# A change to a kernel

A Trainium2 kernel in raw Bass. Each change is traced through the code before it is run; then its result is given, and at the end why.

## The inputs

From the reference program:

~~~python
kernel_name = 'mk_gnn_resnorm_d2_gnn_r32_3a46ba'
~~~

The reference program's inputs, by name, type and shape:

~~~text
x: float32 [50000, 160]
src: int32 [25000]
dst: int32 [25000]
edge_attr_16: float32 [25000, 16]
edge_attr_4: float32 [25000, 4]
edge_attr_64: float32 [25000, 64]
node_vec1: float32 [50000, 1]
L0_gnn_lin1_ws: float32 [64, 64]
L0_gnn_lin1_wv: float32 [32, 32]
L0_gnn_fc_w1: float32 [64, 64]
L0_gnn_fc_w2: float32 [64, 224]
L0_gnn_sc_ws: float32 [64, 96]
L0_gnn_sc_wv: float32 [32, 32]
L0_gnn_lin2_ws: float32 [96, 96]
L0_gnn_lin2_wv: float32 [128, 32]
L1_gnn_Wfc1: float32 [16, 64]
L1_gnn_Wfc2: float32 [64, 192]
L1_gnn_Wsc0: float32 [64, 64]
L1_gnn_Wsc1: float32 [32, 32]
L1_gnn_Wl1_0: float32 [64, 64]
L1_gnn_Wl1_1: float32 [32, 32]
L1_gnn_Wl2_s: float32 [96, 64]
L1_gnn_Wl2_v: float32 [96, 32]
L1_gnn_Wa: float32 [96, 1]
~~~

## The kernel

This version passes the check below. Parts that the changes do not touch are left out, as marked.

~~~python
import math
import numpy as np
import concourse.bass as bass
from concourse import mybir
from contextlib import ExitStack
F32 = mybir.dt.float32
I32 = mybir.dt.int32
ALU = mybir.AluOpType
ACT = mybir.ActivationFunctionType
P = 128
N, E = 50000, 25000
S, V = 64, 32
D = S + 3 * V
M = S + 2 * V
PAIR = 2 * P
NP = -(-E // PAIR)
T = 4
GROUP = T * P
NG = -(-N // GROUP)
N_PAD = NG * GROUP
ROWS = N_PAD + PAIR
H = 64
EPS = 1e-5
WARM = [6, 6]
LAYERS = [
    dict(R=64, W=224, SO=96, SG=96, ROW=192, cross=True),
    dict(R=16, W=192, SO=65, SG=64, ROW=162, cross=False),
]
def wait_count(eng, sem, n):
    if not isinstance(n, int) or n > 0:
        eng.wait_ge(sem, n)
def run_stages(eng, base, count, depth, stages):
    assert (count - depth) % 4 == 0
    for k in range(base, base + depth):
        for lag, f in stages:
            if k - lag >= base:
                f(k - lag, k - lag - base, (k - lag) % 4)
    with eng.Fori(base + depth, base + count - 3, 4) as i:
        for r in range(4):
            for lag, f in stages:
                f(i + (r - lag), i + (r - lag - base), (base + depth + r - lag) % 4)
    for k in range(base + count, base + count + depth):
        for lag, f in stages:
            if k - lag < base + count:
                f(k - lag, k - lag - base, (k - lag) % 4)
def landed(j, turn, ring, per=16):
    return (j - turn) * (per // ring) + per
def stored(n, turn):
    return 16 * len(range(turn, n, 4))
def program(nc, A, out):
    ctx = ExitStack()
    with ctx:
        def sb(name, shape, dt=F32):
            return ctx.enter_context(nc.sbuf_tensor(name, shape, dt))
        def two(name, shape, dt=F32):
            return [sb(f"{name}{u}", shape, dt) for u in range(2)] * 2
        def four(name, shape, dt=F32):
            return [sb(f"{name}{u}", shape, dt) for u in range(4)]
        def sem(name):
            return ctx.enter_context(nc.semaphore(name))
        def sem2(name):
            return [sem(f"{name}{u}") for u in range(2)] * 2
        def sem4(name):
            return [sem(f"{name}{u}") for u in range(4)]
        def dram(name, shape):
            return nc.dram_tensor(name, shape, F32, kind="Internal").ap()
        x1_rows = dram("x1_rows", (N_PAD, D))
        table = [dram(f"table{l}", (ROWS, LAYERS[l]["ROW"])) for l in range(2)]
        ident = sb("ident", [P, P])
        fc1 = [sb("fc1_0", [P, 2 * H]), sb("fc1_1", [32, 2 * H])]
        fc2 = [sb(f"fc2_{l}", [P, LAYERS[l]["W"]]) for l in range(2)]
        lin1_m = [sb(f"lin1_m{l}", [M, M]) for l in range(2)]
        lin1_z = [sb(f"lin1_z{l}", [2 * V, 2 * V]) for l in range(2)]
        mapA = [sb(f"mapA{l}", [P, LAYERS[l]["SO"] + V]) for l in range(2)]
# ... lines 75 to 78 left out
        zeros = sb("zeros", [P, 16 * 192])
        earlier = sb("earlier", [P, PAIR])
# ... lines 81 to 90 left out
        a_all = sb("a_all", [P, NG, T])
# ... lines 92 to 97 left out
        hidT = two("hidT", [P, P])
# ... lines 99 to 105 left out
        sums = two("sums", [P, 2, 192])
# ... lines 107 to 114 left out
        xT = four("xT", [M, GROUP])
        zT = four("zT", [T * V, P])
        x1g = four("x1g", [P, T, D])
        x1z = two("x1z", [P, T, V])
        tab = four("tab", [P, T, 192])
        gate = two("gate", [P, T, 96])
        res = four("res", [P, T, D])
        stats = two("stats", [P, T, 6])
# ... lines 123 to 127 left out
        small = two("small", [P, T, 4])
        W1 = LAYERS[1]["ROW"]
        tab1 = [t_[:, :, :].rearrange("p t c -> p (t c)")[:, 0:T * W1].rearrange("p (t c) -> p t c", c=W1) for t_ in tab]
        ps = ctx.enter_context(nc.psum_tensor("ps", [P, 8 * 512], F32))
        def bank(b, n=512):
            return ps[:, b * 512:b * 512 + n]
        xgT_ps = bank(0, 384).rearrange("p (k e) -> p k e", k=3)
        hidT_ps = bank(1)[:, 384:512]
        h_ps = bank(1, 2 * D).rearrange("p (t c) -> p t c", t=2)
        w_ps = [ps[:, 1024:2048].rearrange("p (t c) -> p t c", t=2)[:, :, 0:L["W"]] for L in LAYERS]
        midT_ps = bank(4, 768).rearrange("p (k e) -> p k e", k=6)
        o_ps = [bank(6, 2 * (L["SO"] + 128)).rearrange("p (t c) -> p t c", t=2) for L in LAYERS]
        sum_ps = [bank(7, 2 * L["ROW"]).rearrange("p (t c) -> p t c", t=2) for L in LAYERS]
        n0_ps = [ps[:, u * 1024:(u + 1) * 1024].rearrange("p (b c) -> p b c", b=2)[:, :, 0:384]
                 .rearrange("p b (t c) -> p b t c", t=2) for u in range(2)]
        x0_ps = [bank(4 + 2 * u).rearrange("p (t c) -> p t c", t=T) for u in range(2)]
        z0_ps = [bank(5 + 2 * u, T * V).rearrange("p (t c) -> p t c", t=T) for u in range(2)]
        x1T_ps = [bank(2 * u) for u in range(2)]
        z1T_ps = [bank(2 * u + 1, P) for u in range(2)]
        n1_ps = [ps[:, (2 + u) * 1024:(3 + u) * 1024].rearrange("p (b c) -> p b c", b=2)[:, :, 0:2 * D]
                 .rearrange("p b (t c) -> p b t c", t=2) for u in range(2)]
        n0_ps, x0_ps, z0_ps, x1T_ps, z1T_ps, n1_ps = [b * 2 for b in (n0_ps, x0_ps, z0_ps, x1T_ps, z1T_ps, n1_ps)]
        s_w = sem("weights_loaded")
        s_all = sem("edge_arrays_loaded")
        s_fill = sem("weights_cleared")
# ... lines 153 to 162 left out
        s_sptick = sem("sp_waited")
        s_atick = sem("act_waited")
        s_dtick = sem("dve_waited")
        s_xz = sem("z_gathered_together")
# ... lines 167 to 172 left out
        s_wd = sem("edge_weights_done")
# ... lines 174 to 192 left out
        s_sumsb = sem("pair_sums_copied")
        s_nxT = sem4("turned_x_loaded")
        s_nx = sem4("node_inputs_loaded")
        s_z1 = sem("self_connection_added")
        s_nT = sem("nodes_turned")
        s_nTsb = sem("nodes_turned_copied")
        s_np = sem("self_connection_done")
        s_xb = sem("x_turned_back")
# ... lines 201 to 204 left out
        s_res = sem("residual_ready")
# ... lines 206 to 209 left out
        s_y = sem("y_ready")
        s_store = sem4("y_stored")
# ... lines 212 to 216 left out
        loads = []
        for l, (w1, w2, l1s, l1v, scs, scv) in enumerate([
                ("L0_gnn_fc_w1", "L0_gnn_fc_w2", "L0_gnn_lin1_ws", "L0_gnn_lin1_wv", "L0_gnn_sc_ws", "L0_gnn_sc_wv"),
                ("L1_gnn_Wfc1", "L1_gnn_Wfc2", "L1_gnn_Wl1_0", "L1_gnn_Wl1_1", "L1_gnn_Wsc0", "L1_gnn_Wsc1")]):
            R = LAYERS[l]["R"]
            for t in range(2):
                loads.append((fc1[l][t * R:(t + 1) * R, t * H:(t + 1) * H], A[w1]))
                loads.append((fc2[l][t * H:(t + 1) * H, :], A[w2]))
            SG = LAYERS[l]["SG"]
            loads.append((lin1_m[l][0:S, 0:S], A[l1s]))
            loads.append((self_m[l][0:S, 0:SG], A[scs]))
# ... lines 228 to 243 left out
        for l, w in ((0, wv), (1, wv1)):
            SO = LAYERS[l]["SO"]
# ... lines 246 to 250 left out
        scales = [
            (fc1[0][:, :], 1 / 8), (fc1[1][:, :], 1 / 4),
            (fc2[0][:, 0:160], 1 / 8), (fc2[0][:, 160:192], 1 / 8 / math.sqrt(3.0)),
            (fc2[0][:, 192:224], 1 / 8 / math.sqrt(2.0)),
            (fc2[1][:, 0:160], 1 / 8), (fc2[1][:, 160:192], 1 / 8 / math.sqrt(3.0)),
            (mapA[0][:, 0:96], i96 / 4), (mapA[0][:, 96:128], 1 / math.sqrt(128.0) / 4),
            (mapB[0][:, :], 1 / math.sqrt(128.0) / 4), (mapC[:, :], 1 / math.sqrt(128.0) / 4),
            (mapA[1][:, :], i96), (mapB[1][:, :], i96)]
        for l in range(2):
            SG = LAYERS[l]["SG"]
            v32 = 1 / math.sqrt(32.0)
            scales += [(lin1_m[l][:, 0:S], 1 / 8), (lin1_m[l][:, S:M], v32), (lin1_z[l][:, :], v32),
                       (self_m[l][:, 0:SG], 1 / 8), (self_m[l][:, SG:SG + 2 * V], v32), (self_z[l][:, :], v32)]
        cleared = [fc1[0], fc1[1], *lin1_m, *lin1_z, *self_m, *self_z,
                   mapA[0], mapA[1], mapB[0], mapB[1], mapC]
        block = ctx.enter_context(nc.Block())
        @block.sync
        def _(sp):
            sp.dma_start(dst_all[:, :], A["dst_col"]).then_inc(s_all, 16)
            sp.dma_start(attr_all[:, :, :].rearrange("p a b -> p (a b)"), A["attr6"]).then_inc(s_all, 16)
            sp.dma_start(a_all[:, :, :].rearrange("p g t -> p (g t)"), A["a_node"]).then_inc(s_all, 16)
            sp.wait_ge(s_fill, 1)
            for dst, src in loads:
                sp.dma_start(dst, src).then_inc(s_w, 16)
            for l in range(2):
                base = l * NP
                def load_src(j, m, u):
                    wait_count(sp, s_gather[u], landed(j - 4, u, 4, 32))
                    sp.dma_start(src_i[u][:, :], A["src_col"][bass.ds(m, 1)].rearrange("a p t -> p (a t)")).then_inc(s_src[u], 16)
                def load_attr(j, m, u):
                    wait_count(sp, s_hid, j - 3)
                    R2 = 2 * LAYERS[l]["R"]
                    sp.dma_start(attrT[u][0:R2, :], A[f"attrT{l}"][bass.ds(m, 1)].rearrange("a k e -> k (a e)")).then_inc(s_attr[u], 16)
                def load_dst_row(j, m, u):
                    wait_count(sp, s_same, j - 3)
                    sp.dma_start(dst_row[u][:, :], A["dst_row"][bass.ds(m, 1), :].partition_broadcast(P)).then_inc(s_drow[u], 16)
                def clear_table1(j, m, u):
                    sp.dma_start(table[1][bass.ds(m * GROUP, GROUP), :].rearrange("(p t) c -> p (t c)", t=T),
                                 zeros[:, 0:T * LAYERS[1]["ROW"]]).then_inc(s_zero[1], 16)
                assert NP == NG
                run_stages(sp, base, NP, 10, [(0, load_src), (0, load_attr), (4, load_dst_row)] + [(4, clear_table1)] * (l == 0))
                W = LAYERS[l]["ROW"]
                def load_turned(g, m, u):
                    wait_count(sp, s_xb, g - 3)
                    sp.dma_start(xT[u][:, :], A["xT"][bass.ds(m, 1)].rearrange("a k n -> k (a n)")).then_inc(s_nxT[u], 16)
                    sp.dma_start(zT[u][:, :], A["zT"][bass.ds(m, 1)].rearrange("a k n -> k (a n)")).then_inc(s_nxT[u], 16)
                def load_x1(g, m, u):
                    wait_count(sp, s_z1, g - 3 - NG)
                    sp.sem_inc(s_sptick, 1)
                    sp.dma_start(x1g[u][:, :, :].rearrange("p t c -> p (t c)"),
                                 x1_rows[bass.ds(m * GROUP, GROUP), :].rearrange("(p t) c -> p (t c)", t=T)).then_inc(s_nxT[u], 32)
                def load_table(g, m, u):
                    if isinstance(m, int) and m == 0:
                        for v in range(2):
                            sp.wait_ge(s_scat[v], (l + 1) * NP * 16)
                    wait_count(sp, s_res, g - 3)
                    sp.sem_inc(s_sptick, 1)
                    sp.dma_start(tab[u][:, :, :].rearrange("p t c -> p (t c)")[:, 0:T * W],
                                 table[l][bass.ds(m * GROUP, GROUP), :].rearrange("(p t) c -> p (t c)", t=T)).then_inc(s_nx[u], 16)
                if l == 0:
                    run_stages(sp, 0, NG, 10, [(0, load_turned), (2, load_table)])
                    sp.dma_start(table[1][N_PAD:ROWS, :].rearrange("(p t) c -> p (t c)", p=P),
                                 zeros[:, 0:2 * LAYERS[1]["ROW"]]).then_inc(s_zero[1], 16)
                else:
                    for u in range(4):
                        sp.wait_ge(s_store[u], stored(NG, u))
                    run_stages(sp, NG, NG, 10, [(0, load_x1), (2, load_table)])
            for u in range(4):
                sp.wait_ge(s_store[u], stored(2 * NG, u))
        @block.gpsimd
        def _(pool):
# ... lines 322 to 324 left out
            nc.gpsimd.memset(quarter[:, :], 0.25)
            nc.gpsimd.iota(spare_i[:, :, :], pattern=[[0, NP], [P, 2]], base=N_PAD, channel_multiplier=1).then_inc(s_step, 1)
            pool.wait_ge(s_step, 1)
            nc.gpsimd.affine_select(out=ident[:, :], in_=ident[:, :], compare_op=ALU.not_equal, fill=1.0,
# ... lines 329 to 332 left out
            for l in range(2):
# ... lines 334 to 344 left out
                def scatter(j, m, u):
# ... lines 346 to 351 left out
                    W = LAYERS[l]["ROW"]
# ... lines 353 to 390 left out
                def scale_gates(g, m, u):
                    pool.wait_ge(s_gate, g + 1)
                    a = a_all[:, bass.ds(m, 1), :].rearrange("p g t -> p (g t)").unsqueeze(2).to_broadcast([P, T, 96])
                    nc.gpsimd.tensor_tensor(gate[u][:, :, :], gate[u][:, :, :], a, ALU.mult).then_inc(s_scgate, 1)
# ... lines 395 to 399 left out
        def _(pe):
# ... lines 401 to 403 left out
            for l in range(2):
                L = LAYERS[l]
                SO, R2 = L["SO"], 2 * L["R"]
                def turn_x(j, m, u):
                    pe.wait_ge(s_gather[u], landed(j, u, 4, 32))
                    pe.wait_ge(s_xz, j + 1)
                    wait_count(pe, s_xgTsb, j)
                    for t in range(2):
                        turn(xgT_ps[:, t, :], xg[u][:, t, 0:M], ident[:, :])
                    turn(xgT_ps[0:2 * V, 2, :], xz[u][:, :, :], ident[:, :]).then_inc(s_xgT, 1)
                def hidden(j, m, u):
                    pe.wait_ge(s_attr[u], landed(j, u, 4))
                    wait_count(pe, s_hidsb, j)
                    mm(hidT_ps, fc1[l][0:R2, :], attrT[u][0:R2, :], start=True, stop=True).then_inc(s_hid, 1)
                def first_map(j, m, u):
                    pe.wait_ge(s_xgTsb, j + 1)
                    wait_count(pe, s_hs, j)
                    pe.wait_ge(s_hidsb, j + 1)
                    for t in range(2):
                        mm(h_ps[:, t, 0:M], xgT[u][:, t, :], lin1_m[l][:, :], start=True, stop=True)
                    mm(h_ps[:, :, M:D], xgT[u][0:2 * V, 2, :], lin1_z[l][:, :], start=True, stop=True).then_inc(s_h, 1)
                def edge_weights(j, m, u):
                    wait_count(pe, s_mid, j)
                    for t in range(2):
                        q = slice(t * H, (t + 1) * H)
                        last = mm(w_ps[l][:, t, :], hidT[u][q, :], fc2[l][q, :], start=True, stop=True)
                    last.then_inc(s_wd, 1)
                def turn_mid(j, m, u):
                    pe.wait_ge(s_mid, j + 1)
                    wait_count(pe, s_midTsb, j)
                    for c in range(2):
                        for t in range(2):
                            last = turn(midT_ps[:, 2 * c + t, :], mid[u][:, t, c * P:(c + 1) * P], ident[:, :])
                    if L["cross"]:
                        for t in range(2):
                            last = turn(midT_ps[0:96, 4 + t, :], mid[u][:, t, 256:352], ident[:, :])
                    last.then_inc(s_midT, 1)
                def second_map(j, m, u):
# ... lines 442 to 444 left out
                    for t in range(2):
# ... lines 446 to 449 left out
                        if L["cross"]:
                            last = mm(o_ps[l][:, t, SO:SO + 3 * V], midT[u][0:96, 4 + t, :], mapC[:, :], start=False,
                                      stop=True, skip_group_check=True)
                    last.then_inc(s_o, 1)
                def sum_pair(j, m, u):
                    pe.wait_ge(s_ms, j + 1)
                    pe.wait_ge(s_mv, j + 1)
                    pe.wait_ge(s_same, j + 1)
                    wait_count(pe, s_sumsb, j)
                    mm(sum_ps[l][:, 0, :], same0[u][:, :], msg[l][u][:, 0, :], start=True, stop=False)
                    mm(sum_ps[l][:, 0, :], same1[u][:, 0:P], msg[l][u][:, 1, :], start=False, stop=True)
                    mm(sum_ps[l][:, 1, :], same1[u][:, P:PAIR], msg[l][u][:, 1, :], start=True, stop=True).then_inc(s_sum, 1)
                if l == 1:
                    pe.wait_ge(s_res, NG)
                run_stages(pe, l * NP, NP, 10, [(1, first_map), (0, hidden), (1, edge_weights), (0, turn_x),
                                                (3, second_map), (2, turn_mid), (5, sum_pair)])
                def self_connection(o, z, u, w_m, w_z):
                    for t in range(T):
                        mm(o[:, t // 2, t % 2, 0:z], xT[u][:, t * P:(t + 1) * P], w_m[:, :], start=True, stop=True)
                    for b in range(2):
                        last = mm(o[:, b, :, z:z + V], zT[u][:, :], w_z[:, b * 2 * V:(b + 1) * 2 * V], start=True, stop=True)
                    last.then_inc(s_np, 1)
                def nodes0(g, m, u):
                    pe.wait_ge(s_nxT[u], landed(g, u, 4, 32))
                    wait_count(pe, s_added, g - 1)
                    self_connection(n0_ps[u], 160, u, self_m[0], self_z[0])
                def turn_back(g, m, u):
                    wait_count(pe, s_res, g - 1)
                    for t in range(T):
                        turn(x0_ps[u][:, t, :], xT[u][:, t * P:(t + 1) * P], ident[:, :])
                    turn(z0_ps[u].rearrange("p t c -> p (t c)"), zT[u][:, :], ident[:, :]).then_inc(s_xb, 1)
                def turn1(g, m, u):
                    pe.wait_ge(s_nxT[u], landed(g, u, 4, 32))
                    pe.wait_ge(s_xz, g + 1 + 2 * NP - NG)
                    wait_count(pe, s_nTsb, g - 1 - NG)
                    for t in range(T):
                        turn(x1T_ps[u][:, t * P:(t + 1) * P], x1g[u][:, t, 0:M], ident[:, :])
                    turn(z1T_ps[u], x1z[u][:, :, :], ident[:, :]).then_inc(s_nT, 1)
                def nodes1(g, m, u):
                    pe.wait_ge(s_nTsb, g + 1 - NG)
                    wait_count(pe, s_z1, g - 1 - NG)
                    self_connection(n1_ps[u], M, u, self_m[1], self_z[1])
                pe.wait_ge(s_sumsb, (l + 1) * NP)
                for _ in range(WARM[l]):
                    mm(ps[:, 0:512], ident[:, :], zeros[:, 0:512], start=True, stop=True)
                if l == 0:
                    run_stages(pe, 0, NG, 6, [(0, nodes0), (1, turn_back)])
                else:
                    run_stages(pe, NG, NG, 6, [(0, turn1), (1, nodes1)])
        @block.scalar
        def _(act):
            copy = nc.scalar.copy
            act.wait_ge(s_w, 16 * len(loads))
            W0 = LAYERS[0]["ROW"]
            for k in range(25):
                n = min(2048, ROWS - k * 2048)
                act.dma_start(table[0][k * 2048:k * 2048 + n, :].rearrange("(p r) c -> p (r c)", p=P),
                              zeros[:, 0:n // P * W0]).then_inc(s_zero[0], 16)
            for l in range(2):
                L = LAYERS[l]
                SO, W = L["SO"], L["ROW"]
                def copy_h(j, m, u):
                    act.wait_ge(s_h, j + 1)
                    if not (isinstance(j, int) and j == (l + 1) * NP - 1):
                        act.wait_ge(s_hid, j + 2)
                    wait_count(act, s_mid, j - 1)
                    copy(hs[u][:, :, 0:D], h_ps[:, :, :])
                    copy(hs[u][:, :, D:D + 2 * V], h_ps[:, :, S:S + 2 * V]).then_inc(s_hs, 1)
                def hidden_act(j, m, u):
                    act.wait_ge(s_hid, j + 1)
                    wait_count(act, s_wd, j - 1)
                    nc.scalar.activation(hidT[u][:, :], hidT_ps, ACT.Silu).then_inc(s_hidsb, 1)
                def copy_z(j, m, u):
                    act.wait_ge(s_gather[u], landed(j, u, 4, 32))
                    wait_count(act, s_xgT, j - 1)
                    copy(xz[u][:, :, :], xg[u][:, :, M:D]).then_inc(s_xz, 1)
                def copy_xT(j, m, u):
                    act.wait_ge(s_xgT, j + 1)
                    wait_count(act, s_h, j - 1)
                    copy(xgT[u][:, 0:2, :], xgT_ps[:, 0:2, :])
                    copy(xgT[u][0:2 * V, 2, :], xgT_ps[0:2 * V, 2, :]).then_inc(s_xgTsb, 1)
                def copy_message(j, m, u):
                    act.wait_ge(s_o, j + 1)
                    wait_count(act, s_sum, j - 1)
                    copy(msg[l][u][:, :, 0:SO], o_ps[l][:, :, 0:SO]).then_inc(s_ms, 1)
                def copy_midT(j, m, u):
                    act.wait_ge(s_midT, j + 1)
                    wait_count(act, s_o, j - 1)
                    last = copy(midT[u][:, 0:4, :], midT_ps[:, 0:4, :])
                    if L["cross"]:
                        last = copy(midT[u][0:96, 4:6, :], midT_ps[0:96, 4:6, :])
                    last.then_inc(s_midTsb, 1)
                def copy_sums(j, m, u):
                    act.wait_ge(s_sum, j + 1)
                    wait_count(act, s_scat[u], landed(j - 2, u % 2, 2, 32))
                    copy(sums[u][:, :, 0:W], sum_ps[l][:, :, :]).then_inc(s_sumsb, 1)
                run_stages(act, l * NP, NP, 10, [(0, copy_z), (1, copy_h), (0, hidden_act), (0, copy_xT),
                                                 (3, copy_message), (2, copy_midT), (5, copy_sums)])
                def gates(g, m, u):
                    act.wait_ge(s_added, g + 1)
                    wait_count(act, s_f, g - 1)
                    for t in range(T):
                        a = a_all[:, bass.ds(m, 1), t:t + 1].rearrange("p g t -> p (g t)")
                        last = nc.scalar.activation(gate[u][:, t, :], tab[u][:, t, 0:96], ACT.Sigmoid, scale=a)
                    last.then_inc(s_gate, 1)
                def copy_z1(g, m, u):
                    act.wait_ge(s_nxT[u], landed(g, u, 4, 32))
                    wait_count(act, s_nT, g - 1 - NG)
                    copy(x1z[u][:, :, :], x1g[u][:, :, M:D]).then_inc(s_xz, 1)
                def copy_nT(g, m, u):
                    act.wait_ge(s_nT, g + 1 - NG)
                    wait_count(act, s_np, g - 1)
                    copy(xT[u][:, :], x1T_ps[u])
                    copy(zT[u][:, :], z1T_ps[u]).then_inc(s_nTsb, 1)
                def normalise(g, m, u):
                    act.wait_ge(s_shift, g + 1)
                    wait_count(act, s_store[u], landed(g - 4, u, 4))
                    for t in range(T):
                        last = nc.scalar.activation(y[u][:, t, :], res[u][:, t, :], ACT.Identity,
                                                    scale=rstd[u][:, t:t + 1], bias=shift[u][:, t:t + 1])
                    last.then_inc(s_y, 1)
                def store(g, m, u):
                    act.wait_ge(s_y, g + 1)
                    act.sem_inc(s_atick, 1)
                    to = x1_rows if l == 0 else out
                    act.dma_start(to[bass.ds(m * GROUP, GROUP), :].rearrange("(p t) c -> p (t c)", t=T),
                                  y[u][:, :, :].rearrange("p t c -> p (t c)")).then_inc(s_store[u], 16)
                run_stages(act, l * NG, NG, 10, ([(0, gates)] if l == 0 else [(0, copy_z1), (1, copy_nT)]) + [(5, store), (4, normalise)])
        @block.vector
        def _(dve):
            tt, stt = nc.vector.tensor_tensor, nc.vector.scalar_tensor_tensor
            for w in cleared:
                nc.vector.memset(w[:, :], 0.0)
            for u in range(2):
                nc.vector.memset(msg[1][u][:, :, 161:162], 1.0)
            nc.vector.memset(zeros[:, :], 0.0).then_inc(s_fill, 1)
            dve.wait_ge(s_w, 16 * len(loads))
            dve.wait_ge(s_fill, 1)
            for w, f in scales:
# ... lines 589 to 596 left out
            def planes(ap):
                return ap.rearrange("p t (i c) -> p t i c", c=V)
            for l in range(2):
                L = LAYERS[l]
                SO = L["SO"]
                def scale_attr(j, m, u):
                    dve.wait_ge(s_gather[u], landed(j, u, 4, 32))
                    at = bass.ds(m * 2, 2)
                    a = xg[u][:, :, D:D + 1].to_broadcast([P, 2, 6])
                    tt(ea_all[:, at, :], attr_all[:, at, :], a, ALU.mult).then_inc(s_ea, 1)
# ... lines 607 to 613 left out
                    def comp(k):
                        return ea_all[:, bass.ds(m * 2, 2), k:k + 3].unsqueeze(3).to_broadcast([P, 2, 3, V])
                    def e0(t):
                        return ea_all[:, bass.ds(m * 2 + t, 1), 0:1].rearrange("p a b -> p (a b)")
# ... lines 618 to 642 left out
                def message_vectors(j, m, u):
                    dve.wait_ge(s_ms, j + 1)
                    wait_count(dve, s_sum, j - 1)
                    e1 = ea_all[:, bass.ds(m * 2, 2), 1:4].unsqueeze(3).to_broadcast([P, 2, 3, V])
                    p32 = o_ps[l][:, :, SO + 3 * V:SO + 4 * V].unsqueeze(2).to_broadcast([P, 2, 3, V])
                    tt(planes(pe1[u][:, :, :]), p32, e1, ALU.mult).then_inc(s_pe1, 1)
                def message_sum(j, m, u):
                    dve.wait_ge(s_pe1, j + 1)
                    tt(msg[l][u][:, :, SO:SO + 3 * V], pe1[u][:, :, :], o_ps[l][:, :, SO:SO + 3 * V], ALU.add).then_inc(s_mv, 1)
                def compare(j, m, u):
                    dve.wait_ge(s_drow[u], landed(j, u, 4))
                    wait_count(dve, s_sum, j - 1)
                    def dst(t):
                        return dst_f[:, bass.ds(m * 2 + t, 1)]
                    nc.vector.tensor_scalar(same0[u][:, :], dst_row[u][:, 0:P], dst(0), None, ALU.is_equal)
                    nc.vector.tensor_scalar(same1[u][:, :], dst_row[u][:, :], dst(1), None, ALU.is_equal).then_inc(s_same, 1)
# ... lines 659 to 666 left out
                def step_rows(j, m, u):
                    dve.wait_ge(s_later, j + 1)
                    tt(step[u][:, :], is_later[u][:, :], to_spare[:, bass.ds(m * 2, 2)], ALU.mult).then_inc(s_stepd, 1)
                def choose_rows(j, m, u):
                    wait_count(dve, s_scat[u], landed(j - 2, u % 2, 2, 32))
                    at = bass.ds(m * 2, 2)
                    if l == 0:
                        dve.wait_ge(s_stepd, j + 1)
                        tt(row_i[u][:, :], step[u][:, :], dst_f[:, at], ALU.add)
                        tt(row_all[:, at], step[u][:, :], dst_f[:, at], ALU.add).then_inc(s_row, 1)
                    else:
                        nc.vector.tensor_copy(row_i[u][:, :], row_all[:, at]).then_inc(s_row, 1)
                if l == 0:
                    run_stages(dve, 0, NP, 10, [
                        (4, message_vectors), (0, scale_attr), (4, compare), (4, message_sum), (4, mark_later),
                        (1, products), (4, step_rows), (5, choose_rows)])
                else:
                    run_stages(dve, NP, NP, 10, [
                        (4, message_vectors), (4, compare), (4, message_sum), (1, products), (5, choose_rows)])
                def add_table(g, m, u):
                    dve.wait_ge(s_np, g + 1)
                    dve.wait_ge(s_nx[u], landed(g, u, 4))
                    t4 = tab[u][:, :, :].rearrange("p (b t) c -> p b t c", b=2)
                    tt(t4, n0_ps[u], t4, ALU.add).then_inc(s_added, 1)
                def gated0(g, m, u):
                    dve.wait_ge(s_scgate, g + 1)
                    wait_count(dve, s_y, g - 3)
                    tt(res[u][:, :, 0:S], tab[u][:, :, 0:S], gate[u][:, :, 0:S], ALU.mult)
                    tt(planes(res[u][:, :, S:D]), planes(tab[u][:, :, 96:192]),
                       gate[u][:, :, S:96].unsqueeze(2).to_broadcast([P, T, 3, V]), ALU.mult).then_inc(s_f, 1)
                def residual0(g, m, u):
                    dve.wait_ge(s_f, g + 1)
                    dve.wait_ge(s_xb, g + 1)
                    tt(res[u][:, :, 0:M], res[u][:, :, 0:M], x0_ps[u], ALU.add)
                    tt(res[u][:, :, M:D], res[u][:, :, M:D], z0_ps[u], ALU.add).then_inc(s_res, 1)
                def residual1(g, m, u):
                    tb, q = tab1[u], small[u]
                    dve.wait_ge(s_nx[u], landed(g, u, 4))
                    wait_count(dve, s_res, g - 1)
                    nc.vector.tensor_scalar(q[:, :, 0], tb[:, :, 161], 1.0, None, ALU.max).then_inc(s_q1, 1)
                    dve.wait_ge(s_np, g + 1)
                    wait_count(dve, s_y, g - 3)
                    def self_connection(t):
                        a = a_all[:, bass.ds(m, 1), t:t + 1].rearrange("p g t -> p (g t)")
                        return stt(res[u][:, t, :], n1_ps[u][:, t // 2, t % 2, :], a, x1g[u][:, t, :], ALU.mult, ALU.add)
                    self_connection(0)
                    dve.wait_ge(s_q1, g + 1 - NG)
                    nc.vector.reciprocal(q[:, :, 1], q[:, :, 0]).then_inc(s_q2, 1)
                    for t in range(1, T):
                        last = self_connection(t)
                    last.then_inc(s_z1, 1)
                def table_row1(g, m, u):
                    dve.wait_ge(s_z1, g + 1 - NG)
                    dve.wait_ge(s_q5, g + 1 - NG)
                    for t in range(T):
                        last = stt(res[u][:, t, :], tab1[u][:, t, 1:161], small[u][:, t, 3:4], res[u][:, t, :], ALU.mult, ALU.add)
                    last.then_inc(s_res, 1)
                def stats_of(g, m, u):
                    dve.wait_ge(s_res, g + 1)
                    wait_count(dve, s_shift, g - 1)
                    for t in range(T):
                        last = nc.vector.bn_stats(stats[u][:, t, :], res[u][:, t, :])
                    last.then_inc(s_bn, 1)
                if l == 0:
                    run_stages(dve, 0, NG, 6, [(2, gated0), (0, add_table), (2, residual0), (3, stats_of)])
                else:
                    run_stages(dve, NG, NG, 6, [(0, residual1), (1, stats_of), (0, table_row1)])
_WEIGHTS = [
    "L0_gnn_lin1_ws", "L0_gnn_lin1_wv", "L0_gnn_fc_w1", "L0_gnn_fc_w2", "L0_gnn_sc_ws", "L0_gnn_sc_wv",
    "L0_gnn_lin2_ws", "L0_gnn_lin2_wv", "L1_gnn_Wfc1", "L1_gnn_Wfc2", "L1_gnn_Wsc0", "L1_gnn_Wsc1",
    "L1_gnn_Wl1_0", "L1_gnn_Wl1_1", "L1_gnn_Wl2_s", "L1_gnn_Wl2_v", "L1_gnn_Wa"]
def kernel(**inputs):
# ... lines 739 to 748 left out
    def edges(v, fill=0):
        p = np.full((NP * PAIR,) + v.shape[1:], fill, v.dtype)
        p[:E] = v
        return p.reshape((NP, 2, P) + v.shape[1:])
# ... lines 753 to 768 left out
    aps = {k[3:]: nc.dram_tensor(k, v.shape, mybir.dt.from_np(v.dtype), kind="ExternalInput").ap()
           for k, v in arrays.items()}
    out = nc.dram_tensor("out_rows", (N_PAD, D), F32, kind="ExternalOutput").ap()
# ... lines 772 to 776 left out
~~~

## The check

Each version is built for the chip and then run in the instruction-level simulator with its race detector on. The run must end, and the outputs must be finite and agree with the reference within bounds. A version can fail by a data race, a semaphore race, a deadlock, NaN or inf, wrong values, a read of memory that it has not written, or a refusal by the build. The simulator fills memory that was never written with NaN and refuses most reads of bytes that still belong to an earlier tile.

## Change 1, to the kernel above

~~~diff
--- before.py
+++ after.py
@@ -21,7 +21,7 @@
 ROWS = N_PAD + PAIR
 H = 64
 EPS = 1e-5
-WARM = [6, 6]
+WARM = 6
 LAYERS = [
     dict(R=64, W=224, SO=96, SG=96, ROW=192, cross=True),
     dict(R=16, W=192, SO=65, SG=64, ROW=162, cross=False),
@@ -43,6 +43,8 @@
         for lag, f in stages:
             if k - lag < base + count:
                 f(k - lag, k - lag - base, (k - lag) % 4)
+def first_of(u):
+    return NG + (u - NG) % 4
 def landed(j, turn, ring, per=16):
     return (j - turn) * (per // ring) + per
 def stored(n, turn):
@@ -65,6 +67,7 @@
         def dram(name, shape):
             return nc.dram_tensor(name, shape, F32, kind="Internal").ap()
         x1_rows = dram("x1_rows", (N_PAD, D))
+        base_rows = dram("base_rows", (N_PAD, D))
         table = [dram(f"table{l}", (ROWS, LAYERS[l]["ROW"])) for l in range(2)]
         ident = sb("ident", [P, P])
         fc1 = [sb("fc1_0", [P, 2 * H]), sb("fc1_1", [32, 2 * H])]
@@ -116,6 +119,7 @@
         zT = four("zT", [T * V, P])
         x1g = four("x1g", [P, T, D])
         x1z = two("x1z", [P, T, V])
+        z1T = four("z1T", [2 * V, 2, P])
         tab = four("tab", [P, T, 192])
         gate = two("gate", [P, T, 96])
         res = four("res", [P, T, D])
@@ -134,7 +138,7 @@
         xgT_ps = bank(0, 384).rearrange("p (k e) -> p k e", k=3)
         hidT_ps = bank(1)[:, 384:512]
         h_ps = bank(1, 2 * D).rearrange("p (t c) -> p t c", t=2)
-        w_ps = [ps[:, 1024:2048].rearrange("p (t c) -> p t c", t=2)[:, :, 0:L["W"]] for L in LAYERS]
+        w_ps = [bank(2, 2 * L["W"]).rearrange("p (t c) -> p t c", t=2) for L in LAYERS]
         midT_ps = bank(4, 768).rearrange("p (k e) -> p k e", k=6)
         o_ps = [bank(6, 2 * (L["SO"] + 128)).rearrange("p (t c) -> p t c", t=2) for L in LAYERS]
         sum_ps = [bank(7, 2 * L["ROW"]).rearrange("p (t c) -> p t c", t=2) for L in LAYERS]
@@ -142,11 +146,10 @@
                  .rearrange("p b (t c) -> p b t c", t=2) for u in range(2)]
         x0_ps = [bank(4 + 2 * u).rearrange("p (t c) -> p t c", t=T) for u in range(2)]
         z0_ps = [bank(5 + 2 * u, T * V).rearrange("p (t c) -> p t c", t=T) for u in range(2)]
-        x1T_ps = [bank(2 * u) for u in range(2)]
-        z1T_ps = [bank(2 * u + 1, P) for u in range(2)]
-        n1_ps = [ps[:, (2 + u) * 1024:(3 + u) * 1024].rearrange("p (b c) -> p b c", b=2)[:, :, 0:2 * D]
-                 .rearrange("p b (t c) -> p b t c", t=2) for u in range(2)]
-        n0_ps, x0_ps, z0_ps, x1T_ps, z1T_ps, n1_ps = [b * 2 for b in (n0_ps, x0_ps, z0_ps, x1T_ps, z1T_ps, n1_ps)]
+        x1T_ps = bank(5, 2 * P)
+        z1T_ps = bank(5)[0:2 * V, 2 * P:3 * P]
+        n1_ps = bank(3, 2 * D).rearrange("p (t c) -> p t c", t=2)
+        n0_ps, x0_ps, z0_ps = [b * 2 for b in (n0_ps, x0_ps, z0_ps)]
         s_w = sem("weights_loaded")
         s_all = sem("edge_arrays_loaded")
         s_fill = sem("weights_cleared")
@@ -194,6 +197,10 @@
         s_nxT = sem4("turned_x_loaded")
         s_nx = sem4("node_inputs_loaded")
         s_z1 = sem("self_connection_added")
+        s_x1z = sem("z_of_x1_together")
+        s_n1 = sem("self_connection_done_layer1")
+        s_bstore = sem4("base_stored")
+        s_base = sem4("base_loaded")
         s_nT = sem("nodes_turned")
         s_nTsb = sem("nodes_turned_copied")
         s_np = sem("self_connection_done")
@@ -287,18 +294,33 @@
                 def clear_table1(j, m, u):
                     sp.dma_start(table[1][bass.ds(m * GROUP, GROUP), :].rearrange("(p t) c -> p (t c)", t=T),
                                  zeros[:, 0:T * LAYERS[1]["ROW"]]).then_inc(s_zero[1], 16)
+                def load_x1(g, m, u):
+                    v = u % 4
+                    wait_count(sp, s_bstore[v], landed(g - 4, first_of(v), 4))
+                    sp.sem_inc(s_sptick, 1)
+                    sp.dma_start(x1g[v][:, :, :].rearrange("p t c -> p (t c)"),
+                                 x1_rows[bass.ds(m * GROUP, GROUP), :].rearrange("(p t) c -> p (t c)", t=T)).then_inc(s_nxT[v], 32)
+                def store_base(g, m, u):
+                    v = u % 4
+                    sp.wait_ge(s_z1, 2 * (g + 1 - NG))
+                    sp.dma_start(base_rows[bass.ds(m * GROUP, GROUP), :].rearrange("(p t) c -> p (t c)", t=T),
+                                 x1g[v][:, :, :].rearrange("p t c -> p (t c)")).then_inc(s_bstore[v], 16)
                 assert NP == NG
-                run_stages(sp, base, NP, 10, [(0, load_src), (0, load_attr), (4, load_dst_row)] + [(4, clear_table1)] * (l == 0))
+                if l == 1:
+                    for u in range(4):
+                        sp.wait_ge(s_store[u], stored(NG, u))
+                run_stages(sp, base, NP, 10, [(0, load_src), (0, load_attr), (4, load_dst_row)] +
+                           ([(4, clear_table1)] if l == 0 else [(4, store_base), (0, load_x1)]))
                 W = LAYERS[l]["ROW"]
                 def load_turned(g, m, u):
                     wait_count(sp, s_xb, g - 3)
                     sp.dma_start(xT[u][:, :], A["xT"][bass.ds(m, 1)].rearrange("a k n -> k (a n)")).then_inc(s_nxT[u], 16)
                     sp.dma_start(zT[u][:, :], A["zT"][bass.ds(m, 1)].rearrange("a k n -> k (a n)")).then_inc(s_nxT[u], 16)
-                def load_x1(g, m, u):
-                    wait_count(sp, s_z1, g - 3 - NG)
+                def load_base(g, m, u):
+                    wait_count(sp, s_res, g - 3)
                     sp.sem_inc(s_sptick, 1)
                     sp.dma_start(x1g[u][:, :, :].rearrange("p t c -> p (t c)"),
-                                 x1_rows[bass.ds(m * GROUP, GROUP), :].rearrange("(p t) c -> p (t c)", t=T)).then_inc(s_nxT[u], 32)
+                                 base_rows[bass.ds(m * GROUP, GROUP), :].rearrange("(p t) c -> p (t c)", t=T)).then_inc(s_base[u], 16)
                 def load_table(g, m, u):
                     if isinstance(m, int) and m == 0:
                         for v in range(2):
@@ -313,8 +335,8 @@
                                  zeros[:, 0:2 * LAYERS[1]["ROW"]]).then_inc(s_zero[1], 16)
                 else:
                     for u in range(4):
-                        sp.wait_ge(s_store[u], stored(NG, u))
-                    run_stages(sp, NG, NG, 10, [(0, load_x1), (2, load_table)])
+                        sp.wait_ge(s_bstore[u], landed(2 * NG - 4 + (u - 2 * NG) % 4, first_of(u), 4))
+                    run_stages(sp, NG, NG, 10, [(0, load_base), (2, load_table)])
             for u in range(4):
                 sp.wait_ge(s_store[u], stored(2 * NG, u))
         @block.gpsimd
@@ -459,10 +481,39 @@
                     mm(sum_ps[l][:, 0, :], same0[u][:, :], msg[l][u][:, 0, :], start=True, stop=False)
                     mm(sum_ps[l][:, 0, :], same1[u][:, 0:P], msg[l][u][:, 1, :], start=False, stop=True)
                     mm(sum_ps[l][:, 1, :], same1[u][:, P:PAIR], msg[l][u][:, 1, :], start=True, stop=True).then_inc(s_sum, 1)
+                def turn1(g, b, u):
+                    v = u % 4
+                    pe.wait_ge(s_nxT[v], landed(g, v, 4, 32))
+                    pe.wait_ge(s_x1z, g + 1 - NG)
+                    wait_count(pe, s_nTsb, 2 * (g - NG) + b)
+                    for t in range(2):
+                        turn(x1T_ps[:, t * P:(t + 1) * P], x1g[v][:, 2 * b + t, 0:M], ident[:, :])
+                    turn(z1T_ps, x1z[v][:, 2 * b:2 * b + 2, :], ident[:, :]).then_inc(s_nT, 1)
+                def nodes1(g, b, u):
+                    v = u % 4
+                    pe.wait_ge(s_nTsb, 2 * (g - NG) + b + 1)
+                    wait_count(pe, s_z1, 2 * (g - NG) + b)
+                    for t in range(2):
+                        q = slice((2 * b + t) * P, (2 * b + t + 1) * P)
+                        mm(n1_ps[:, t, 0:M], xT[v][:, q], self_m[1][:, :], start=True, stop=True)
+                    mm(n1_ps[:, :, M:D], z1T[v][:, b, :], self_z[1][0:2 * V, 0:2 * V], start=True, stop=True).then_inc(s_n1, 1)
+                def turn1a(g, m, u):
+                    turn1(g, 0, u)
+                def turn1b(g, m, u):
+                    turn1(g, 1, u)
+                def nodes1a(g, m, u):
+                    nodes1(g, 0, u)
+                def nodes1b(g, m, u):
+                    nodes1(g, 1, u)
                 if l == 1:
                     pe.wait_ge(s_res, NG)
-                run_stages(pe, l * NP, NP, 10, [(1, first_map), (0, hidden), (1, edge_weights), (0, turn_x),
-                                                (3, second_map), (2, turn_mid), (5, sum_pair)])
+                if l == 0:
+                    run_stages(pe, 0, NP, 10, [(1, first_map), (0, hidden), (1, edge_weights), (0, turn_x),
+                                               (3, second_map), (2, turn_mid), (5, sum_pair)])
+                else:
+                    run_stages(pe, NP, NP, 10, [(1, first_map), (0, hidden), (1, edge_weights), (2, nodes1a), (0, turn_x),
+                                                (1, turn1a), (3, second_map), (2, turn_mid), (1, turn1b),
+                                                (2, nodes1b), (5, sum_pair)])
                 def self_connection(o, z, u, w_m, w_z):
                     for t in range(T):
                         mm(o[:, t // 2, t % 2, 0:z], xT[u][:, t * P:(t + 1) * P], w_m[:, :], start=True, stop=True)
@@ -478,24 +529,11 @@
                     for t in range(T):
                         turn(x0_ps[u][:, t, :], xT[u][:, t * P:(t + 1) * P], ident[:, :])
                     turn(z0_ps[u].rearrange("p t c -> p (t c)"), zT[u][:, :], ident[:, :]).then_inc(s_xb, 1)
-                def turn1(g, m, u):
-                    pe.wait_ge(s_nxT[u], landed(g, u, 4, 32))
-                    pe.wait_ge(s_xz, g + 1 + 2 * NP - NG)
-                    wait_count(pe, s_nTsb, g - 1 - NG)
-                    for t in range(T):
-                        turn(x1T_ps[u][:, t * P:(t + 1) * P], x1g[u][:, t, 0:M], ident[:, :])
-                    turn(z1T_ps[u], x1z[u][:, :, :], ident[:, :]).then_inc(s_nT, 1)
-                def nodes1(g, m, u):
-                    pe.wait_ge(s_nTsb, g + 1 - NG)
-                    wait_count(pe, s_z1, g - 1 - NG)
-                    self_connection(n1_ps[u], M, u, self_m[1], self_z[1])
-                pe.wait_ge(s_sumsb, (l + 1) * NP)
-                for _ in range(WARM[l]):
-                    mm(ps[:, 0:512], ident[:, :], zeros[:, 0:512], start=True, stop=True)
                 if l == 0:
+                    pe.wait_ge(s_sumsb, NP)
+                    for _ in range(WARM):
+                        mm(ps[:, 0:512], ident[:, :], zeros[:, 0:512], start=True, stop=True)
                     run_stages(pe, 0, NG, 6, [(0, nodes0), (1, turn_back)])
-                else:
-                    run_stages(pe, NG, NG, 6, [(0, turn1), (1, nodes1)])
         @block.scalar
         def _(act):
             copy = nc.scalar.copy
@@ -543,8 +581,28 @@
                     act.wait_ge(s_sum, j + 1)
                     wait_count(act, s_scat[u], landed(j - 2, u % 2, 2, 32))
                     copy(sums[u][:, :, 0:W], sum_ps[l][:, :, :]).then_inc(s_sumsb, 1)
-                run_stages(act, l * NP, NP, 10, [(0, copy_z), (1, copy_h), (0, hidden_act), (0, copy_xT),
-                                                 (3, copy_message), (2, copy_midT), (5, copy_sums)])
+                def copy_z1(g, m, u):
+                    v = u % 4
+                    act.wait_ge(s_nxT[v], landed(g, v, 4, 32))
+                    wait_count(act, s_nT, 2 * (g - 1 - NG))
+                    copy(x1z[v][:, :, :], x1g[v][:, :, M:D]).then_inc(s_x1z, 1)
+                def copy_nT(g, b, u):
+                    v = u % 4
+                    act.wait_ge(s_nT, 2 * (g - NG) + b + 1)
+                    wait_count(act, s_n1, 2 * (g - NG - 3) + b)
+                    copy(xT[v][:, 2 * b * P:2 * (b + 1) * P], x1T_ps)
+                    copy(z1T[v][:, b, :], z1T_ps).then_inc(s_nTsb, 1)
+                def copy_nTa(g, m, u):
+                    copy_nT(g, 0, u)
+                def copy_nTb(g, m, u):
+                    copy_nT(g, 1, u)
+                if l == 0:
+                    run_stages(act, 0, NP, 10, [(0, copy_z), (1, copy_h), (0, hidden_act), (0, copy_xT),
+                                                (3, copy_message), (2, copy_midT), (5, copy_sums)])
+                else:
+                    run_stages(act, NP, NP, 10, [(0, copy_z), (1, copy_h), (0, hidden_act), (0, copy_xT),
+                                                 (1, copy_nTa), (3, copy_message), (2, copy_midT), (0, copy_z1),
+                                                 (1, copy_nTb), (5, copy_sums)])
                 def gates(g, m, u):
                     act.wait_ge(s_added, g + 1)
                     wait_count(act, s_f, g - 1)
@@ -552,15 +610,6 @@
                         a = a_all[:, bass.ds(m, 1), t:t + 1].rearrange("p g t -> p (g t)")
                         last = nc.scalar.activation(gate[u][:, t, :], tab[u][:, t, 0:96], ACT.Sigmoid, scale=a)
                     last.then_inc(s_gate, 1)
-                def copy_z1(g, m, u):
-                    act.wait_ge(s_nxT[u], landed(g, u, 4, 32))
-                    wait_count(act, s_nT, g - 1 - NG)
-                    copy(x1z[u][:, :, :], x1g[u][:, :, M:D]).then_inc(s_xz, 1)
-                def copy_nT(g, m, u):
-                    act.wait_ge(s_nT, g + 1 - NG)
-                    wait_count(act, s_np, g - 1)
-                    copy(xT[u][:, :], x1T_ps[u])
-                    copy(zT[u][:, :], z1T_ps[u]).then_inc(s_nTsb, 1)
                 def normalise(g, m, u):
                     act.wait_ge(s_shift, g + 1)
                     wait_count(act, s_store[u], landed(g - 4, u, 4))
@@ -574,7 +623,7 @@
                     to = x1_rows if l == 0 else out
                     act.dma_start(to[bass.ds(m * GROUP, GROUP), :].rearrange("(p t) c -> p (t c)", t=T),
                                   y[u][:, :, :].rearrange("p t c -> p (t c)")).then_inc(s_store[u], 16)
-                run_stages(act, l * NG, NG, 10, ([(0, gates)] if l == 0 else [(0, copy_z1), (1, copy_nT)]) + [(5, store), (4, normalise)])
+                run_stages(act, l * NG, NG, 10, [(0, gates)] * (l == 0) + [(5, store), (4, normalise)])
         @block.vector
         def _(dve):
             tt, stt = nc.vector.tensor_tensor, nc.vector.scalar_tensor_tensor
@@ -676,13 +725,24 @@
                         tt(row_all[:, at], step[u][:, :], dst_f[:, at], ALU.add).then_inc(s_row, 1)
                     else:
                         nc.vector.tensor_copy(row_i[u][:, :], row_all[:, at]).then_inc(s_row, 1)
+                def add_self(g, m, b, u):
+                    v = u % 4
+                    dve.wait_ge(s_n1, 2 * (g - NG) + b + 1)
+                    for t in range(2):
+                        a = a_all[:, bass.ds(m, 1), 2 * b + t:2 * b + t + 1].rearrange("p g t -> p (g t)")
+                        last = stt(x1g[v][:, 2 * b + t, :], n1_ps[:, t, :], a, x1g[v][:, 2 * b + t, :], ALU.mult, ALU.add)
+                    last.then_inc(s_z1, 1)
+                def add_self_a(g, m, u):
+                    add_self(g, m, 0, u)
+                def add_self_b(g, m, u):
+                    add_self(g, m, 1, u)
                 if l == 0:
                     run_stages(dve, 0, NP, 10, [
                         (4, message_vectors), (0, scale_attr), (4, compare), (4, message_sum), (4, mark_later),
                         (1, products), (4, step_rows), (5, choose_rows)])
                 else:
                     run_stages(dve, NP, NP, 10, [
-                        (4, message_vectors), (4, compare), (4, message_sum), (1, products), (5, choose_rows)])
+                        (4, message_vectors), (4, compare), (4, message_sum), (2, add_self_a), (1, products), (5, choose_rows), (2, add_self_b)])
                 def add_table(g, m, u):
                     dve.wait_ge(s_np, g + 1)
                     dve.wait_ge(s_nx[u], landed(g, u, 4))
@@ -699,27 +759,19 @@
                     dve.wait_ge(s_xb, g + 1)
                     tt(res[u][:, :, 0:M], res[u][:, :, 0:M], x0_ps[u], ALU.add)
                     tt(res[u][:, :, M:D], res[u][:, :, M:D], z0_ps[u], ALU.add).then_inc(s_res, 1)
-                def residual1(g, m, u):
+                def mean_factor(g, m, u):
                     tb, q = tab1[u], small[u]
                     dve.wait_ge(s_nx[u], landed(g, u, 4))
                     wait_count(dve, s_res, g - 1)
                     nc.vector.tensor_scalar(q[:, :, 0], tb[:, :, 161], 1.0, None, ALU.max).then_inc(s_q1, 1)
-                    dve.wait_ge(s_np, g + 1)
-                    wait_count(dve, s_y, g - 3)
-                    def self_connection(t):
-                        a = a_all[:, bass.ds(m, 1), t:t + 1].rearrange("p g t -> p (g t)")
-                        return stt(res[u][:, t, :], n1_ps[u][:, t // 2, t % 2, :], a, x1g[u][:, t, :], ALU.mult, ALU.add)
-                    self_connection(0)
                     dve.wait_ge(s_q1, g + 1 - NG)
                     nc.vector.reciprocal(q[:, :, 1], q[:, :, 0]).then_inc(s_q2, 1)
-                    for t in range(1, T):
-                        last = self_connection(t)
-                    last.then_inc(s_z1, 1)
                 def table_row1(g, m, u):
-                    dve.wait_ge(s_z1, g + 1 - NG)
+                    dve.wait_ge(s_base[u], landed(g, first_of(u), 4))
                     dve.wait_ge(s_q5, g + 1 - NG)
+                    wait_count(dve, s_y, g - 3)
                     for t in range(T):
-                        last = stt(res[u][:, t, :], tab1[u][:, t, 1:161], small[u][:, t, 3:4], res[u][:, t, :], ALU.mult, ALU.add)
+                        last = stt(res[u][:, t, :], tab1[u][:, t, 1:161], small[u][:, t, 3:4], x1g[u][:, t, :], ALU.mult, ALU.add)
                     last.then_inc(s_res, 1)
                 def stats_of(g, m, u):
                     dve.wait_ge(s_res, g + 1)
@@ -730,7 +782,7 @@
                 if l == 0:
                     run_stages(dve, 0, NG, 6, [(2, gated0), (0, add_table), (2, residual0), (3, stats_of)])
                 else:
-                    run_stages(dve, NG, NG, 6, [(0, residual1), (1, stats_of), (0, table_row1)])
+                    run_stages(dve, NG, NG, 6, [(0, mean_factor), (1, stats_of), (0, table_row1)])
 _WEIGHTS = [
     "L0_gnn_lin1_ws", "L0_gnn_lin1_wv", "L0_gnn_fc_w1", "L0_gnn_fc_w2", "L0_gnn_sc_ws", "L0_gnn_sc_wv",
     "L0_gnn_lin2_ws", "L0_gnn_lin2_wv", "L1_gnn_Wfc1", "L1_gnn_Wfc2", "L1_gnn_Wsc0", "L1_gnn_Wsc1",
~~~

### Trace

1. Hunks, in order.
 - `WARM` becomes a scalar; `first_of(u)` is new.
 - DRAM `base_rows` and SBUF `z1T` (four slots) are new.
 - PSUM: `w_ps` shrinks from banks 2 and 3 to bank 2. `x1T_ps` and `z1T_ps` go to bank 5, and `n1_ps` to bank 3, single-buffered.
 - Semaphores `s_x1z`, `s_n1`, `s_bstore[4]` and `s_base[4]` are new.
 - SP: `load_x1` and `store_base` join the layer 1 edge loop; `load_base` replaces the node-phase load; the store waits move earlier.
 - PE: `turn1a/b` and `nodes1a/b` join the edge loop; the layer 1 warm-up and node loop go.
 - ACT: `copy_z1` and `copy_nTa/b` join the edge loop.
 - DVE: `add_self_a/b` are added; `residual1` becomes `mean_factor`; `table_row1` reads `x1g`.

2. Constants. NG = NP = 98, GROUP = 512, base 98 in layer 1. 98-10 = 88 divides by 4, and u is the absolute index mod 4. `first_of` gives 100, 101, 98, 99 for u = 0..3.

3. Does `s_bstore` count correctly? For g = 98, v = 2, `landed(94, 98, 4)` = 0, so the wait is skipped. For g = 102 it is 16, the store of 98. For g = 150, v = 2, `landed(146, 98, 4)` = 208 = 13 stores (98, 102, .., 146). The final waits are for 192+u: 384, 384, 400, 400, that is 24+24+25+25 = 98 stores. One store per slot is in flight, because `load_x1` waits for it. Exact.

4. `s_nxT` goes on from layer 0. Slot 2 had 24 loads (2..94), so 768. At g = 98, `landed(98, 2, 4, 32)` = 800, reached by the `then_inc(..., 32)`. Slot 0 has 25 loads, and g = 100 asks for 832. Layer 0's loads were consumed before `pe.wait_ge(s_res, NG)`.

5. `s_base[u]`: `landed(g, first_of(u), 4)` gives 16 for the first and 32 for the next. `load_base` waits `s_res >= g-3`; at g = 102 that is 99, reached by `table_row1(98)`, the last reader of `x1g[2]`. The first four loads follow all `s_bstore` waits. Both the slot and the `base_rows` rows are then written and ordered.

6. `x1g` inside the edge loop. Slot g is read by `copy_z1` and `turn1a/b`, changed in place by `add_self`, then stored behind `s_z1 >= 2*(g+1-NG)`. At g = 98 that is 2, both halves. `s_z1` follows `s_n1`, which follows the PE transposes, which waited on `s_x1z`. So the store is behind every reader, and the next load waits for the store to land. `stt` has one PSUM input, `n1_ps`, so the operands stay legal.

7. `x1z` has two slots. `copy_z1(g)` waits `s_nT >= 2*(g-1-NG)`; at g = 100 this is 2, both turns of 98. `xT` and `z1T` have four slots: `copy_nT(102, 0)` waits `s_n1 >= 2`, more than the one needed from group 98. First copies into `xT` follow `s_nT`, after PE left layer 0.

8. PSUM banks 5 and 3. `midT_ps` columns 512:768 lie in bank 5, but only under `L["cross"]`, false in layer 1; there the copies read `midT_ps[:, 0:4, :]`, bank 4. `turn1` waits `s_nTsb >= 2*(g-NG)+b`, every earlier copy; `nodes1` waits `s_z1` in the same way, every earlier `add_self`. Layer 0's readers of banks 3 and 5 (`copy_midT`, `add_table`, `residual0`) are before `s_res = 98`. No cross-engine overlap in these banks.

9. Is there a wait cycle? Take relative trip k = 20.
 - PE: `nodes1a(18)` needs `s_nTsb >= 37` (ACT trip 19) and `s_z1 >= 36` (`add_self_b(17)`, DVE trip 19). `turn1a(19)` needs `s_x1z >= 20` and `s_nTsb >= 38`, both from ACT trip 19. `turn1b(19)` needs `copy_nTa(19)`, which on ACT trip 20 stands after `copy_xT(20)`, fed by the earlier `turn_x(20)`. `nodes1b(18)` needs `add_self_a(18)`, DVE trip 20, fed by `nodes1a(18)`.
 - DVE: what precedes `add_self_a(18)` is work for pair 16, whose `copy_message(16)` was on ACT trip 19.
 - SP: `store_base(16)` needs `s_z1 >= 34`, DVE trip 18; `load_x1(20)` follows it.
 - ACT: `copy_z1(20)` needs only that load.
 Each edge goes to an earlier place. In the first trips the negative counts are dropped by `wait_count`; in the drain, k = 98..107, the lags run out in the same order. No cycle in the printed lines.

10. Removed blocks and their waits. `s_np` is no longer raised in layer 1, and the printed layer 1 waits on it are gone too. `s_xz` is now raised by `copy_z` alone; `turn_x` asks `j+1`, 99 at j = 98, which fits. `s_sumsb >= 2*NP` guarded only banks that the removed node loop reused. `table_row1` gained `wait_count(dve, s_y, g-3)` for `res`. `mean_factor` keeps `s_res >= g-1` for the two `small` slots. `factor` is left out, so its waits are not visible.

11. Shapes and values. `z1T[v][:, b, :]` is K = 64, and `self_z[1][0:64, 0:64]` is the part that the old b = 0 product used for its first two node columns. If both diagonal blocks hold the same weight, as the old layout implies, b = 1 agrees; the filling lines are left out. `n1_ps` uses 320 of 512 columns. Base plus the aggregated row is the old sum in the same order: self connection onto x1, then the table.

12. The early `s_store[u] >= stored(98, u)` waits stand after SP's own layer 0 node loads, and ACT's layer 0 stores need nothing from SP's layer 1 work. This gates the `x1_rows` reads. `store_base` has a wait without `sem_inc(s_sptick, 1)`, but `load_src` has that form as well; no printed line waits on that semaphore.

13. `w_ps` in one bank: 448 columns for layer 0, 384 for layer 1, within 512. Both products use `start=True` with no accumulation, so clearing bits loses no data. Readers are held off by `wait_count(pe, s_mid, j)`, though `products` is left out. One question remains: the two matmuls read `hidT[u][q, :]` at rows 0:64 and 64:128, which are different row tiles, and now write one bank with no wait between them. The Trainium skill's PSUM page says that different row tiles must not access one bank at the same time, and that on the chip this raises `PSUM_COLLISION`. In the old code they had separate banks. The columns are disjoint and both writes are on one in-order engine, whose matmuls the TensorE page says start and complete in program order. So no bytes are contested; whether the detector counts row tiles as a bank conflict is not shown.

14. Space grows by 4 KiB per partition for `z1T`, and ten semaphores are added. The totals cannot be formed from the printed lines, but both are small against 224 KiB and 256.

15. Weighing. Counts, slots and order close everywhere printed. The one open fault is the pair of row-tile writes into bank 2, a genuine hazard on the chip that the detector may report as a bank conflict. The riskiest new access otherwise is the in-place `x1g` update and reload, closed by `wait_count(sp, s_bstore[v], landed(g - 4, first_of(v), 4))`. A pass is the likelier forecast, with a PSUM conflict as the main alternative.

Verdict before the run: it passes the check (chance of passing: 62 in 100).

### Result

The version failed with a data race.

~~~text
PsumBankConflict: PSUM bank conflict (core 0): PE WRITE(ps) and the earlier PE WRITE(ps) both use PSUM bank 2, partitions 0-31, and nothing orders them: the earlier instruction is PE instruction #9 and engine PE is only synchronized with PE instructions through #4. PSUM collision: two Tensor Engine matmuls from different row tiles (stationary operands at SBUF partitions 0 and 64, tiling mode 64x128) write the same PSUM bank quadrant (partitions 0-127 and 0-127) without ordering. The PE array runs different row tiles of one tiling mode concurrently; on trn2 this is NRT error 1004 (PSUM_COLLISION) at 4 or more fp32 columns per matmul and silently wrong sums at 1-2 columns.
Prior Instruction I-2174 :  PE Matmult out=[dt.float32@ps_set+1024:[[4096, 128], [1, 224]]] in=[dt.float32@fc2_0_set:[[224, 64], [1, 224]], dt.float32@hidT0_set:[[128, 64], [1, 128]]] start_tensor_calc=True stop_tensor_calc=True tile_size=(64, 128) tile_position=(0, 0) 
Current Instruction I-2175 :  PE Matmult out=[dt.float32@ps_set+1248:[[4096, 128], [1, 224]]] in=[dt.float32@fc2_0_set+14336:[[224, 64], [1, 224]], dt.float32@hidT0_set+8192:[[128, 64], [1, 128]]] start_tensor_calc=True stop_tensor_calc=True tile_size=(64, 128) tile_position=(64, 0)  update:S[edge_weights_done]++1
~~~

## Trying a fix

Step 13 found it: the one-bank `w_ps` puts `edge_weights`' products I-2174 (`ps+1024`, row tile 0) and I-2175 (`ps+1248`, row tile 64) in bank 2. PE is synchronized only through #4; the earlier write is #9. A completion wait between them keeps bank 3 for `n1_ps`.

~~~diff
--- before.py
+++ after.py
@@ -175,4 +175,5 @@
         s_hs = sem("h_copied")
         s_wd = sem("edge_weights_done")
+        s_wd0 = sem("first_edge_weights_done")
         s_ea = sem("edge_attr_scaled")
         s_prod = sem("dot_products_ready")
@@ -449,5 +450,9 @@
                     for t in range(2):
                         q = slice(t * H, (t + 1) * H)
+                        if t == 1:
+                            pe.wait_ge(s_wd0, j + 1)
                         last = mm(w_ps[l][:, t, :], hidT[u][q, :], fc2[l][q, :], start=True, stop=True)
+                        if t == 0:
+                            last.then_inc(s_wd0, 1)
                     last.then_inc(s_wd, 1)
                 def turn_mid(j, m, u):
~~~

The first product raises `s_wd0` on completion, and the second waits for `j + 1`, one increment per pair across both layers. The next pair's first product already follows `s_mid`, so row tiles alternate in order. The new wait depends only on the preceding PE matmul and cannot close a cycle. One more semaphore is spent. A fault in the layer 1 pipeline, which the early stop left untested, or in left-out lines is the main remaining risk. Chance of passing: 80 in 100.

The patched version passed the check.

The run confirms that the `s_wd0` wait orders the two products, and that nothing else in the pipeline fails the check; the patched version was not run on a chip. The patch cures the fault and gives up overlap of the two products in both layers, though `n1_ps` needs bank 3 only in layer 1. The forecast's "already follows `s_mid`" rests on the left-out lines of `products`.

## Why change 1 failed

The Trainium skill's PSUM page decides the case: different row tiles may not access one bank at the same time, and software must order them; disjoint columns do not help. Before the change the 512-column stride of `w_ps` gave each product its own bank. A chip can meet this fault: the page measured the error at four or more columns, and the two reported matmuls write 224 each. This kernel was not run there.

The trace in hindsight. Step 13 met the fault and let it go: "no bytes are contested; whether the detector counts row tiles as a bank conflict is not shown." It let disjoint columns and one in-order queue stand for an order between the two writes. The PSUM page that the step itself cites denies this for row tiles. The slices 0:64 and 64:128, the 448 columns in one bank and the missing wait were all in view. Step 15 then ranked this breach below a pass.

Step 9's "`copy_z1(20)` needs only that load" is false: the stage also waits for `s_nT` to reach 38, which PE raises with `turn1b(18)` on trip 19, so no cycle follows from it. The patched version's pass bears out the absence of a deadlock.

To carry over. When a change packs PSUM outputs into one bank, check the stationary operands' start partitions of the matmuls that write it: writes from different row tiles of one tiling mode to the same bank and 32-partition quadrant must be ordered by a wait for completion or an explicit drain, or moved to separate banks, even on disjoint columns of one in-order engine.
